# A change to a kernel

A Trainium2 kernel in raw Bass. Each change is traced through the code before it is run; then its result is given, and at the end why.

## The inputs

From the reference program:

~~~python
kernel_name = 'mk_vit_tower_cls_d1_tok_img1024_r4_0a2d14'
~~~

The reference program's inputs, by name, type and shape:

~~~text
x: float32 [64, 3, 96, 96]
cls_tok: float32 [1, 1, 256]
L0_tok_W: float32 [256, 768]
L0_tok_b: float32 [256]
L0_attn_W_key: float32 [256, 256]
L0_attn_W_query: float32 [256, 256]
L0_attn_W_value: float32 [256, 256]
L0_attn_W_proj: float32 [256, 256]
L0_ffn_weight: float32 [256, 256]
L0_ffn_bias: float32 [256]
~~~

## The kernel

This version passes the check below. Parts that the changes do not touch are left out, as marked.

~~~python
from contextlib import ExitStack
import concourse.bass as bass
from concourse import mybir
ACT = mybir.ActivationFunctionType
ALU = mybir.AluOpType
F32 = mybir.dt.float32
F32R = mybir.dt.float32r
BF16 = mybir.dt.bfloat16
F16 = mybir.dt.float16
I32 = mybir.dt.int32
AX_X = mybir.AxisListType.X
IMAGES, CHANNELS, SIDE, PATCH = 64, 3, 96, 16
DIM, HEADS = 256, 16
HEAD = DIM // HEADS
TOKENS = 1 + (SIDE // PATCH) ** 2
PER_GROUP = 3
ROWS = PER_GROUP * TOKENS
GROUPS = -(-IMAGES // PER_GROUP)
PATCH_DIM = CHANNELS * PATCH * PATCH
CHUNKS = PATCH_DIM // 128
HALVES = DIM // 128
EPS = 1e-5
FP8_MAX = 448.0
SCORE_SCALE = (DIM ** -0.5) ** 2 * HEAD ** -0.5
ONES = 1.0 / (DIM ** -0.5) ** 2
MASKED = -(2.0 ** 100)
MASK_ROW = 64
PAIRS = GROUPS // 2
# ... lines 29 to 34 stand in the diff
        def sb(name, shape, dt=F32):
            return ctx.enter_context(nc.sbuf_tensor(name, shape, dt))
        def sem(name):
            return ctx.enter_context(nc.semaphore(name))
        w_tok_sb = sb("w_tok_sb", [128, CHUNKS, DIM])
        w_tok_high = sb("w_tok_high", [128, CHUNKS, DIM], F32R)
# ... lines 41 to 46 stand in the diff
        parity_sb = sb("parity_sb", [128, 2])
        aux_keys_sb = sb("aux_keys_sb", [AUX, HEADS, ROWS])
        aux_keys_bf = sb("aux_keys_bf", [AUX, HEADS, ROWS], BF16)
        aux_queries_sb = sb("aux_queries_sb", [AUX, ROWS])
        aux_bf = sb("aux_bf", [AUX, ROWS], BF16)
        minus_half = sb("minus_half", [128, 1])
# ... lines 53 to 58 stand in the diff
        x_sb = [sb(f"x_sb{p}", [128, CHUNKS, ROWS]) for p in range(2)]
        x_high = [sb(f"x_high{p}", [128, CHUNKS, ROWS], F32R) for p in range(2)]
        x_low = [sb(f"x_low{p}", [128, CHUNKS, ROWS], F32R) for p in range(2)]
        stats = [sb(f"stats{p}", [ROWS, 6]) for p in range(2)]
        mean_var = [sb(f"mean_var{p}", [ROWS, 2]) for p in range(2)]
        var_eps = [sb(f"var_eps{p}", [ROWS, 1]) for p in range(2)]
# ... lines 65 to 70 stand in the diff
        k_low = [sb(f"k_low{p}", [128, HALVES, ROWS], F32R) for p in range(2)]
        q_full = sb("q_full", [128, HALVES, 2, ROWS])
        q_high = [sb(f"q_high{p}", [128, HALVES, 2, ROWS], F32R) for p in range(2)]
        q_low = [sb(f"q_low{p}", [128, HALVES, 2, ROWS], F32R) for p in range(2)]
        v_parts = [sb(f"v_parts{p}", [ROWS, HEADS, PARTS, VW], BF16) for p in range(2)]
        v_rest = sb("v_rest", [ROWS, HEADS, HEAD])
        row_max = sb("row_max", [ROWS, HEADS])
        probs = sb("probs", [ROWS, HEADS, ROWS])
        probs_high = sb("probs_high", [ROWS, HEADS, ROWS], F16)
        probs_low = sb("probs_low", [ROWS, HEADS, ROWS], F16)
# ... lines 81 to 87 stand in the diff
        amax_all = sb("amax_all", [128, 2])
        amax_inv = sb("amax_inv", [128, 2])
        fp8_scale = sb("fp8_scale", [128, 2])
        fp8_unscale = sb("fp8_unscale", [128, 2])
        unscale = sb("unscale", [128, 1])
        w_t = sb("w_t", [128, HALVES * DIM])
        w_magic = sb("w_magic", [128, HALVES * DIM])
        w_sum = sb("w_sum", [128, HALVES * DIM])
        w_fp8 = sb("w_fp8", [128, HALVES, DIM], BF16)
        y_scaled = [sb(f"y_scaled{p}", [ROWS, 2 * DIM]) for p in range(2)]
        y_clip = [sb(f"y_clip{p}", [ROWS, 2 * DIM]) for p in range(2)]
        y_magic = [sb(f"y_magic{p}", [ROWS, 2 * DIM]) for p in range(2)]
        y_sum = [sb(f"y_sum{p}", [ROWS, 2 * DIM]) for p in range(2)]
        y_fp8 = [sb(f"y_fp8{p}", [ROWS, 2, DIM], BF16) for p in range(2)]
        y_fp8_t = [sb(f"y_fp8_t{p}", [128, 4, 112], BF16) for p in range(2)]
        ffn = [sb(f"ffn{p}", [ROWS, 2, DIM], BF16) for p in range(2)]
        result = [sb(f"result{p}", [ROWS, 2, DIM]) for p in range(2)]
        bank = [ctx.enter_context(nc.psum_tensor(f"bank{b}", [128, 512], F32)) for b in range(4)]
        scores = [ctx.enter_context(nc.psum_tensor(f"scores{b}", [128, 2, 512], F32)) for b in range(2)]
        x_loaded = [sem(f"x_loaded{p}") for p in range(2)]
        w_tok_loaded = [sem(f"w_tok_loaded{part}") for part in range(2)]
        row_terms_loaded = sem("row_terms_loaded")
        masks_loaded = sem("masks_loaded")
        consts_loaded = sem("consts_loaded")
        qkv_weights_loaded = sem("qkv_weights_loaded")
        late_weights_loaded = sem("late_weights_loaded")
        w_ffn_loaded = sem("w_ffn_loaded")
        row_add_ready = sem("row_add_ready")
        w_high_ready, w_low_ready = sem("w_high_ready"), sem("w_low_ready")
# ... lines 117 to 122 stand in the diff
        k_high_ready = sem("k_high_ready")
        masks_ready = sem("masks_ready")
        ident_ready = sem("ident_ready")
        tok_done, h_added, stats_done, aggr_done, eps_added, rstd_ready, ln_ready = [
            sem(n) for n in ("tok_done", "h_added", "stats_done", "aggr_done", "eps_added", "rstd_ready", "ln_ready")]
        t1_done, t1_copied, q_done, k_done, v_done, q_copied, k_copied, v_copied = [
            sem(n) for n in ("t1_done", "t1_copied", "q_done", "k_done", "v_done", "q_copied", "k_copied", "v_copied")]
        scores_done, max_ready, mt_done, shift_high, shift_ready, shifted_done, exp_done = [
            sem(n) for n in ("scores_done", "max_ready", "mt_done", "shift_high", "shift_ready", "shifted_done", "exp_done")]
        pv_done, sum_inverted, attn_ready, t2_done, t2_copied, proj_done, h2_added = [
            sem(n) for n in ("pv_done", "sum_inverted", "attn_ready", "t2_done", "t2_copied", "proj_done", "h2_added")]
        stats2_done, aggr2_done, eps2_added, rstd2_ready, normed_ready, amax_ready = [
            sem(n) for n in ("stats2_done", "aggr2_done", "eps2_added", "rstd2_ready", "normed_ready", "amax_ready")]
        col_ready, col_turned, one_ready, row_ready, amax_spread = [
            sem(n) for n in ("col_ready", "col_turned", "one_ready", "row_ready", "amax_spread")]
        scale_step, w_step, w_ready, x_scale_ready = [
            sem(n) for n in ("scale_step", "w_step", "w_ready", "x_scale_ready")]
        y_scaled_done, y_clipped, y_exponent, y_magic_done, y_summed, y_rounded = [
            sem(n) for n in ("y_scaled_done", "y_clipped", "y_exponent", "y_magic_done", "y_summed", "y_rounded")]
        y_turned, y_t_copied, ffn_done, ffn_ready, result_ready = [
            sem(n) for n in ("y_turned", "y_t_copied", "ffn_done", "ffn_ready", "result_ready")]
        stored = [sem(f"stored{p}") for p in range(2)]
        def groups(n):
            return min(n, GROUPS) if isinstance(n, int) else n
        def wait(eng, semaphore, n):
            if not isinstance(n, int) or n > 0:
                eng.wait_ge(semaphore, n)
        def runs(i, lead):
            return not isinstance(i, int) or 0 <= i + lead < GROUPS
        def pass_one(eng, step, after={}):
            for i in range(-3, 3):
                step(i, i % 2)
                if i in after:
                    after[i]()
            with eng.Fori(3, GROUPS - 4, 2) as i:
                step(i, 1)
                step(i + 1, 0)
            for i in range(GROUPS - 3, GROUPS + 2):
                step(i, i % 2)
        def pass_two(eng, step):
            for u in range(3):
                step(u, u % 2, 0)
            with eng.Fori(3, 8, 2) as u:
                step(u, 1, 0)
                step(u + 1, 0, 0)
            step(9, 1, 0)
            step(10, 0, 1)
# ... lines 170 to 173 left out
        def _(sp):
# ... lines 175 to 184 left out
            sp.dma_start(w_q_sb[:, :, :], w_q).then_inc(qkv_weights_loaded, 16)
            sp.dma_start(w_k_sb[:, :, :], w_k).then_inc(qkv_weights_loaded, 16)
            sp.dma_start(w_v_sb[:, :, :], w_v).then_inc(qkv_weights_loaded, 16)
            sp.dma_start(aux_queries_sb[:, :], aux_queries).then_inc(masks_loaded, 16)
            sp.dma_start(aux_keys_sb[:, :, :], aux_keys).then_inc(masks_loaded, 16)
            sp.dma_start(ffn_bias_sb[:, :], ffn_bias).then_inc(late_weights_loaded, 16)
            sp.dma_start(w_proj_sb[:, :, :], w_proj).then_inc(late_weights_loaded, 16)
# ... lines 192 to 201 left out
                else:
                    sp.dma_start(out_rows[2 * u * ROWS:(2 * u + 1) * ROWS, :], result[p][:, 0, :]).then_inc(stored[p], 16)
                    new = IMAGES * TOKENS - (GROUPS - 1) * ROWS
                    sp.dma_start(out_rows[(GROUPS - 1) * ROWS:IMAGES * TOKENS, :],
                                 result[p][ROWS - new:ROWS, 1, :]).then_inc(stored[p], 16)
            pass_two(sp, store)
            sp.wait_ge(stored[0], 6 * 32)
            sp.wait_ge(stored[1], 5 * 32)
        @block.tensor
# ... lines 211 to 217 stand in the diff
                mm.then_inc(t1_done, 1)
            def turn_max(g):
                pe.wait_ge(max_ready, 2 * g + 2)
                wait(pe, h2_added, g - 1)
                pe.transpose(bank[1][0:HEADS, 0:ROWS], row_max[:, :], ident_sb[0:ROWS, 0:ROWS]).then_inc(mt_done, 1)
            def patches(g, p):
                pe.wait_ge(x_low_ready, g + 1)
                wait(pe, k_copied, g - 1)
                products = [(x_high[p], w_tok_high), (x_high[p], w_tok_low), (x_low[p], w_tok_high)]
                for c in range(CHUNKS):
                    for n, (xs, ws) in enumerate(products):
                        mm = pe.matmul(bank[2][0:ROWS, 0:DIM], xs[:, c, :], ws[:, c, :],
                                       start=(c == 0 and n == 0), stop=(c == CHUNKS - 1 and n == 2))
                mm.then_inc(tok_done, 1)
            def weighted_values(g, p):
                pe.wait_ge(v_parts_ready, g + 1)
                for b, out_bank in ((0, 3), (1, 0)):
                    pe.wait_ge(probs_low_ready, 2 * g + 1 + b)
                    if b == 0:
                        pe.wait_ge(v_copied, groups(g + 2))
                    else:
                        pe.wait_ge(t1_copied, groups(g + 3))
                    for s in range(8):
                        head = SLOT_HEAD[b * 8 + s]
                        at = (head // 8 * 4 + head % 4) * PARTS * VW
                        for part in (probs_high, probs_low):
                            mm = pe.matmul(bank[out_bank][0:ROWS, at:at + PARTS * VW], part[:, b * 8 + s, :],
                                           v_parts[p][:, head, :, :], start=(part is probs_high), stop=(part is probs_low))
                    mm.then_inc(pv_done, 1)
            def queries_and_keys(g):
                pe.wait_ge(t1_copied, g + 1)
                for w, b, done in ((w_q_sb, 1, q_done), (w_k_sb, 2, k_done)):
                    if b == 1:
                        wait(pe, shift_ready, g)
                    else:
                        wait(pe, h_added, groups(g + 2))
                    for half in range(HALVES):
                        for c in range(HALVES):
                            mm = pe.matmul(bank[b][:, half * ROWS:(half + 1) * ROWS],
                                           w[:, c, half * 128:(half + 1) * 128], ln_t[:, c, :],
# ... lines 258 to 267 stand in the diff
                for c in range(HALVES):
                    mm = pe.transpose(bank[0][:, c * 112:c * 112 + ROWS], attn[:, c * 8:(c + 1) * 8, :],
                                      ident_sb[0:ROWS, 0:ROWS])
                mm.then_inc(t2_done, 1)
            def shifted_scores(g, p):
                pe.wait_ge(shift_ready, g + 1)
                pe.wait_ge(q_low_ready, g + 1)
                products = [(k_high[p], q_high[p]), (k_high[p], q_low[p]), (k_low[p], q_high[p])]
                for b in range(2):
                    for s in range(8):
                        pe.matmul(scores[b][0:ROWS, s // 4, (s % 4) * ROWS:(s % 4 + 1) * ROWS],
                                  aux_keys_bf[:, b * 8 + s, :], aux_bf[:, :],
                                  start=(s % 4 == 0), stop=False, skip_group_check=True)
                    for half in range(HALVES):
                        for n, (ks, qs) in enumerate(products):
                            for j in range(2):
                                r = 32 * (2 * b + j)
                                mm = pe.matmul(scores[b][0:ROWS, j, half * 2 * ROWS:(half + 1) * 2 * ROWS],
                                               ks[r:r + 32, half, :], qs[r:r + 32, half, :, :],
# ... lines 287 to 297 stand in the diff
                pe.wait_ge(k_copied, g + 1)
                for b in range(2):
                    wait(pe, exp_done, 2 * g - 1 + b)
                    for j in range(2):
                        pe.matmul(scores[b][0:ROWS, j, 0:4 * ROWS], aux_bf[MASK_ROW:AUX, :],
                                  aux_keys_bf[MASK_ROW:AUX, 0:4, :], start=True, stop=False, skip_group_check=True)
                    for half in range(HALVES):
                        for j in range(2):
                            r = 32 * (2 * b + j)
                            mm = pe.matmul(scores[b][0:ROWS, j, half * 2 * ROWS:(half + 1) * 2 * ROWS],
                                           q_plain[r:r + 32, half, :], k_parity[r:r + 32, half, :, :],
# ... lines 309 to 318 stand in the diff
                    weighted_values(i - 1, 1 - p)
                if runs(i, 1):
                    queries_and_keys(i + 1)
                if runs(i, -1):
                    turn_attention(i - 1)
                if runs(i, 0):
                    shifted_scores(i, p)
                if runs(i, 1):
# ... lines 327 to 337 stand in the diff
                pe.wait_ge(y_rounded, u + 1)
                turned = bank[p][:, :].bitcast(BF16)
                for k in range(2):
                    for c in range(HALVES):
                        s = (2 * k + c) * 112
                        mm = pe.transpose(turned[:, s:s + ROWS], y_fp8[p][:, k, c * 128:(c + 1) * 128],
                                          ident_bf[0:ROWS, 0:ROWS])
                mm.then_inc(y_turned, 1)
                pe.wait_ge(y_t_copied, u + 1)
                wait(pe, ffn_ready, u - 1)
                for k in range(2):
                    for c in range(HALVES):
# ... lines 350 to 369 stand in the diff
        @block.scalar
        def _(act):
            def round_patches(g, p):
                act.wait_ge(x_loaded[p], (g // 2 + 1) * 16 if isinstance(g, int) else (g + 2 - p) * 8)
                wait(act, tok_done, g - 1)
                act.activation(x_high[p][:, :, :], x_sb[p][:, :, :], ACT.Copy).then_inc(x_high_ready, 1)
# ... lines 376 to 383 stand in the diff
                wait(act, q_low_ready, g)
                src = bank[1][:, 0:HALVES * ROWS].rearrange("p (c t) -> p c t", c=2)
                act.activation(q_plain[:, :, :], src, ACT.Copy)
                for e in range(2):
                    ins = act.activation(q_full[:, :, e, :], src, ACT.Copy, scale=parity_sb[:, e:e + 1])
                ins.then_inc(q_copied, 1)
            def round_values(g, p):
                act.wait_ge(v_done, g + 1)
                wait(act, pv_done, 2 * g - 2)
                act.activation(v_parts[p][:, :, 0, 0:HEAD], bank[3][0:ROWS, 0:DIM].rearrange("p (h d) -> p h d", h=HEADS),
                               ACT.Copy).then_inc(v_high_ready, 1)
# ... lines 395 to 401 stand in the diff
                    act.wait_ge(shifted_done, 2 * g + 1 + b)
                    wait(act, probs_low_ready, 2 * g - 1 + b)
                    wait(act, pv_done, 2 * g - 1 + b)
                    for dst in (probs, probs_high):
                        ins = act.activation(dst[:, b * 8:(b + 1) * 8, :].rearrange("p (j s) t -> p j (s t)", j=2),
                                             scores[b][0:ROWS, :, 0:4 * ROWS], ACT.Exp)
                    ins.then_inc(exp_done, 1)
            def step(i, p):
                if runs(i, 1):
# ... lines 411 to 416 stand in the diff
                    copy_attn_t(i - 1)
                if runs(i, 0):
                    exponentials(i)
                if runs(i, 1):
                    round_values(i + 1, 1 - p)
            def scale_pair(u, p):
                wait(act, y_clipped, u - 1)
                act.activation(y_scaled[p][:, :], normed[:, bass.ds(u * 2, 2), :].rearrange("p g d -> p (g d)"),
                               ACT.Copy, scale=fp8_scale[0:ROWS, 1:2]).then_inc(y_scaled_done, 1)
            def copy_turned(u, p):
                act.wait_ge(y_turned, u + 1)
                wait(act, ffn_done, u - 1)
                turned = bank[p][:, :].bitcast(BF16)[:, 0:448].rearrange("p (s t) -> p s t", s=4)
                act.activation(y_fp8_t[p][:, :, 0:ROWS], turned[:, :, 0:ROWS], ACT.Copy).then_inc(y_t_copied, 1)
            def convert_constants():
                act.wait_ge(consts_loaded, 32)
                act.activation(ident_bf[:, :], ident_sb[:, :], ACT.Copy).then_inc(ident_ready, 1)
                act.wait_ge(masks_loaded, 32)
# ... lines 435 to 440 stand in the diff
                    act.wait_ge(w_tok_loaded[part], 16)
                    act.activation(w_tok_high[:, cs, :], w_tok_sb[:, cs, :], ACT.Copy).then_inc(w_high_ready, 1)
            pass_one(act, step, {-3: round_tok_weights, -2: convert_constants})
            act.wait_ge(x_scale_ready, 1)
            for u in range(2):
                scale_pair(u, u)
            def scale_ahead(u, p, last):
                if not isinstance(u, int) or u + 2 < PAIRS:
                    scale_pair(u + 2, p)
                copy_turned(u, p)
# ... lines 451 to 456 stand in the diff
            for p in range(2):
                pool.memset(v_parts[p][:, :, :, HEAD:VW], 0.0).then_inc(v_zeroed, 1)
            pool.wait_ge(v_zeroed, 2)
            for p in range(2):
                pool.memset(v_parts[p][:, :, 0, HEAD:VW], ONES).then_inc(pool_consts, 1)
            pool.wait_ge(pool_consts, 5)
            def inverse_deviation(g, q, aggr, added, ready):
                pool.wait_ge(aggr, g + 1)
                pool.tensor_tensor(var_eps[q][:, :], mean_var[q][:, 1:2], eps_col[0:ROWS, :], ALU.add).then_inc(added, 1)
                pool.wait_ge(added, g + 1)
                pool.tensor_tensor(rstd[q][:, :], var_eps[q][:, :], minus_half[0:ROWS, :], ALU.pow).then_inc(ready, 1)
            def low_patches(g, p):
                pool.wait_ge(x_high_ready, g + 1)
# ... lines 470 to 475 stand in the diff
                pool.tensor_tensor(q_low[p][:, :, :, :], q_full[:, :, :, :], q_high[p][:, :, :, :].bitcast(F32),
                                   ALU.subtract).then_inc(q_low_ready, 1)
            def low_values(g, p):
                pool.wait_ge(v_middle_ready, g + 1)
                pool.tensor_tensor(v_parts[p][:, :, 2, 0:HEAD], v_rest[:, :, :], v_parts[p][:, :, 1, 0:HEAD],
                                   ALU.subtract).then_inc(v_parts_ready, 1)
            def low_probs(g):
                for b in range(2):
                    pool.wait_ge(exp_done, 2 * g + 1 + b)
                    wait(pool, pv_done, 2 * g - 1 + b)
                    part = slice(b * 8, (b + 1) * 8)
# ... lines 487 to 504 stand in the diff
                wait(pool, y_turned, u - 1)
                pool.tensor_tensor(y_fp8[p][:, :, :].rearrange("p g d -> p (g d)"), y_sum[p][:, :], y_magic[p][:, :],
                                   ALU.subtract).then_inc(y_rounded, 1)
            def add_residual(u, p):
                pool.wait_ge(ffn_ready, u + 1)
                wait(pool, stored[p], (u // 2) * 32 if isinstance(u, int) else (u - p) * 16)
                pool.tensor_tensor(result[p][:, :, :], ffn[p][:, :, :], h[:, bass.ds(u * 2, 2), :], ALU.add).then_inc(result_ready, 1)
            def round_and_add(u, p, last):
                round_pair(u, p)
                if not isinstance(u, int) or u > 1:
                    add_residual(u - 2, p)
            pool.wait_ge(h2_kept, GROUPS)
            pass_two(pool, round_and_add)
            for u in range(PAIRS - 2, PAIRS):
                add_residual(u, u % 2)
        @block.vector
        def _(dve):
            def split_max(g):
                dve.wait_ge(mt_done, g + 1)
                wait(dve, shifted_done, 2 * g)
                dve.tensor_copy(aux_bf[0:HEADS, :], bank[1][0:HEADS, 0:ROWS]).then_inc(shift_high, 1)
# ... lines 526 to 531 stand in the diff
                dve.tensor_tensor(tok[0][:, :], bank[2][0:ROWS, 0:DIM], row_add_sb[:, :], ALU.add).then_inc(h_added, 1)
            def token_statistics(g):
                dve.wait_ge(row_add_ready, 1)
                dve.wait_ge(h_added, g + 1)
                dve.tensor_copy(h[:, bass.ds(g, 1), :].rearrange("p g d -> p (g d)"), tok[0][:, :]).then_inc(h_kept, 1)
                dve.bn_stats(stats[0][:, :], tok[0][:, :]).then_inc(stats_done, 1)
                dve.wait_ge(row_add_ready, 1)
                dve.wait_ge(stats_done, g + 1)
                dve.bn_aggr(mean_var[0][:, :], stats[0][:, :]).then_inc(aggr_done, 1)
            def layernorm(g):
                dve.wait_ge(rstd_ready, g + 1)
                wait(dve, t1_done, g)
                dve.tensor_scalar(ln[:, :], tok[0][:, :], mean_var[0][:, 0:1], rstd[0][:, 0:1],
                                  ALU.subtract, ALU.mult).then_inc(ln_ready, 1)
            def split_keys(g, p):
                dve.wait_ge(k_done, g + 1)
                wait(dve, scores_done, 2 * g)
                wait(dve, shifted_done, 2 * g - 2)
                src = bank[2][:, 0:HALVES * ROWS].rearrange("p (c t) -> p c t", c=2)
                dve.tensor_copy(k_high[p][:, :, :], src).then_inc(k_high_ready, 1)
                for e in range(2):
                    dve.tensor_scalar(k_parity[:, :, e, :], src, parity_sb[:, e:e + 1], None, ALU.mult)
                dve.wait_ge(k_high_ready, g + 1)
                dve.tensor_tensor(k_low[p][:, :, :], src, k_high[p][:, :, :].bitcast(F32), ALU.subtract).then_inc(k_copied, 1)
# ... lines 556 to 558 left out
            def middle_values(g, p):
                dve.wait_ge(v_high_ready, g + 1)
                wait(dve, v_parts_ready, g)
                dve.tensor_tensor(v_rest[:, :, :], bank[3][0:ROWS, 0:DIM].rearrange("p (h d) -> p h d", h=HEADS),
                                  v_parts[p][:, :, 0, 0:HEAD], ALU.subtract).then_inc(v_copied, 1)
                dve.wait_ge(v_copied, g + 1)
                dve.tensor_copy(v_parts[p][:, :, 1, 0:HEAD], v_rest[:, :, :]).then_inc(v_middle_ready, 1)
            def maxima(g):
                wait(dve, mt_done, g)
# ... lines 568 to 572 left out
            def add_attention(g):
                dve.wait_ge(proj_done, g + 1)
                dve.wait_ge(h_kept, g + 1)
                wait(dve, normed_ready, g)
                hg = h[:, bass.ds(g, 1), :].rearrange("p g d -> p (g d)")
                dve.tensor_tensor(tok[1][:, :], bank[1][0:ROWS, 0:DIM], hg, ALU.add).then_inc(h2_added, 1)
# ... lines 579 to 587 left out
            def second_layernorm(g):
                dve.wait_ge(rstd2_ready, g + 1)
                ng = normed[:, bass.ds(g, 1), :].rearrange("p g d -> p (g d)")
                dve.tensor_scalar(ng, tok[1][:, :], mean_var[1][:, 0:1], rstd[1][:, 0:1], ALU.subtract, ALU.mult).then_inc(normed_ready, 1)
                dve.wait_ge(normed_ready, g + 1)
                dve.tensor_reduce(group_amax[:, bass.ds(g, 1)], ng, AX_X, ALU.max, apply_absolute_value=True).then_inc(amax_ready, 1)
            def divide_by_sum(g):
                for b, src_bank in ((0, 3), (1, 0)):
                    dve.wait_ge(pv_done, 2 * g + 1 + b)
                    dst = weighted[:, :, :].rearrange("p (f b q) d -> p f b q d", f=2, b=2)[:, :, b]
                    src = bank[src_bank][0:ROWS, 0:8 * PARTS * VW].rearrange("p (h n d) -> p h d n", h=8, n=PARTS)
                    for f in range(2):
                        ins = dve.tensor_reduce(dst[:, f], src[:, f * 4:(f + 1) * 4], AX_X, ALU.add)
# ... lines 601 to 604 left out
                wait(dve, t2_done, g)
# ... lines 606 to 608 left out
            def step(i, p):
                if runs(i, 2):
                    tokens(i + 2)
                if runs(i, 0):
                    split_max(i)
                if runs(i, -1):
                    divide_by_sum(i - 1)
                if runs(i, 2):
                    token_statistics(i + 2)
                if runs(i, -2):
                    second_statistics(i - 2)
                if runs(i, 1):
                    split_keys(i + 1, 1 - p)
                if runs(i, 2):
# ... lines 623 to 640 stand in the diff
                dve.wait_ge(scale_step, 4 * n + 1)
                dve.reciprocal(amax_inv[:, n:n + 1], amax_all[:, n:n + 1]).then_inc(scale_step, 1)
                dve.wait_ge(scale_step, 4 * n + 2)
                dve.tensor_scalar(fp8_scale[:, n:n + 1], amax_inv[:, n:n + 1], FP8_MAX, FP8_MAX, ALU.mult, ALU.min).then_inc(scale_step, 1)
                dve.wait_ge(scale_step, 4 * n + 3)
                dve.reciprocal(fp8_unscale[:, n:n + 1], fp8_scale[:, n:n + 1]).then_inc(scale_step, 1)
                dve.wait_ge(scale_step, 4 * n + 4)
            def fp8_exponent(magic, value, done):
                dve.tensor_scalar(magic.bitcast(I32), value.bitcast(I32), 0x7F800000, None, ALU.bitwise_and).then_inc(done, 1)
# ... lines 650 to 652 left out
            def largest_weight():
                for part in range(2):
                    cs = slice(part * CHUNKS // 2, (part + 1) * CHUNKS // 2)
                    dve.wait_ge(w_high_ready, part + 1)
                    dve.tensor_tensor(w_tok_low[:, cs, :], w_tok_sb[:, cs, :], w_tok_high[:, cs, :].bitcast(F32),
                                      ALU.subtract).then_inc(w_low_ready, 1)
                dve.wait_ge(row_terms_loaded, 32)
                dve.tensor_tensor(row_add_sb[:, :], row_add_sb[:, :], row_pos_sb[:, :], ALU.add).then_inc(row_add_ready, 1)
                dve.wait_ge(row_add_ready, 1)
                dve.wait_ge(w_ffn_loaded, 16)
# ... lines 663 to 676 stand in the diff
                fp8_magic(w_magic[:, :], w_step)
                dve.wait_ge(w_step, 4)
                dve.tensor_tensor(w_sum[:, :], w_t[:, :], w_magic[:, :], ALU.add).then_inc(w_step, 1)
                dve.wait_ge(w_step, 5)
                dve.tensor_tensor(w_fp8[:, :, :].rearrange("p c d -> p (c d)"), w_sum[:, :], w_magic[:, :],
                                  ALU.subtract).then_inc(w_ready, 1)
            def clip_pair(u, p):
                dve.wait_ge(y_scaled_done, u + 1)
                wait(dve, y_summed, u - 1)
                dve.tensor_scalar(y_clip[p][:, :], y_scaled[p][:, :], FP8_MAX, -FP8_MAX, ALU.min, ALU.max).then_inc(y_clipped, 1)
            def exponents(u, p):
                dve.wait_ge(y_clipped, u + 1)
                wait(dve, y_rounded, u - 1)
# ... lines 690 to 693 left out
            def add_magic(u, p):
                dve.wait_ge(y_magic_done, u + 1)
                dve.tensor_tensor(y_sum[p][:, :], y_clip[p][:, :], y_magic[p][:, :], ALU.add).then_inc(y_summed, 1)
            def unscale_group(u, p, k):
                if k == 0:
                    dve.wait_ge(ffn_done, u + 1)
                    wait(dve, result_ready, u - 1)
                ins = dve.scalar_tensor_tensor(out=ffn[p][:, k, :], in0=scores[p][0:ROWS, 0, k * DIM:(k + 1) * DIM],
                                               scalar=unscale[0:ROWS, 0:1], in1=ffn_bias_sb[:, :],
# ... lines 703 to 712 stand in the diff
            for u in range(2):
                clip_pair(u, u)
            for u in range(1):
                exponents(u, u)
                magic_numbers(u, u)
                add_magic(u, u)
            def round_and_unscale(u, p, last):
                peeled = isinstance(u, int)
                if not last:
# ... lines 722 to 735 left out
def _positions(np):
    d = DIM // 2
# ... lines 738 to 754 left out
def kernel(**inputs):
# ... lines 756 to 761 left out
    rows = np.zeros((IMAGES, TOKENS, PATCH_DIM), np.float32)
    rows[:, 1:] = patches.reshape(IMAGES, TOKENS - 1, PATCH_DIM)
    starts = [min(g * PER_GROUP, IMAGES - PER_GROUP) for g in range(GROUPS)]
    x = np.stack([rows[s:s + PER_GROUP].reshape(ROWS, CHUNKS, 128).transpose(2, 1, 0) for s in starts])
# ... lines 766 to 787 left out
    args.append(nc.dram_tensor("out", (IMAGES, TOKENS, DIM), F32, kind="ExternalOutput").ap())
    vit_block(nc, *args)
    return run_bass_kernel_spmd(nc, [arrays], core_ids=[0]).results[0]["out"]
~~~

## The check

Each version is built for the chip and then run in the instruction-level simulator with its race detector on. The run must end, and the outputs must be finite and agree with the reference within bounds. A version can fail by a data race, a semaphore race, a deadlock, NaN or inf, wrong values, a read of memory that it has not written, or a refusal by the build. The simulator fills memory that was never written with NaN and refuses most reads of bytes that still belong to an earlier tile.

## Change 1, to the kernel above

~~~diff
--- before.py
+++ after.py
@@ -29,6 +29,7 @@
 AUX = MASK_ROW + TOKENS + PER_GROUP
 VW = HEAD + 1
 PARTS = 3
+WARM_UP = 15
 def vit_block(nc, x, w_tok, row_add, row_pos, w_q, w_k, w_v, w_proj, w_ffn, ffn_bias,
               ident, parity, aux_keys, aux_queries, out):
     with ExitStack() as ctx:
@@ -41,6 +42,8 @@
         w_tok_low = sb("w_tok_low", [128, CHUNKS, DIM], F32R)
         w_q_sb, w_k_sb, w_v_sb, w_proj_sb, w_ffn_sb = [
             sb(f"{n}_sb", [128, HALVES, DIM]) for n in ("w_q", "w_k", "w_v", "w_proj", "w_ffn")]
+        w_v_high, w_v_low, w_proj_high, w_proj_low = [
+            sb(n, [128, HALVES, DIM], F32R) for n in ("w_v_high", "w_v_low", "w_proj_high", "w_proj_low")]
         row_add_sb, row_pos_sb, ffn_bias_sb = [sb(f"{n}_sb", [ROWS, DIM]) for n in ("row_add", "row_pos", "ffn_bias")]
         ident_sb = sb("ident_sb", [128, 128])
         ident_bf = sb("ident_bf", [128, 128], BF16)
@@ -53,6 +56,7 @@
         eps_col = sb("eps_col", [128, 1])
         tok = [sb(f"tok{k}", [ROWS, DIM]) for k in range(2)]
         one_row = sb("one_row", [1, 128])
+        warm = sb("warm", [128, 4 * ROWS], BF16)
         h = sb("h", [ROWS, GROUPS, DIM])
         normed = sb("normed", [ROWS, GROUPS, DIM])
         group_amax = sb("group_amax", [ROWS, GROUPS])
@@ -65,6 +69,8 @@
         rstd = [sb(f"rstd{p}", [ROWS, 1]) for p in range(2)]
         ln = sb("ln", [ROWS, DIM])
         ln_t = sb("ln_t", [128, HALVES, ROWS])
+        ln_high = sb("ln_high", [128, HALVES, ROWS], F32R)
+        ln_low = sb("ln_low", [128, HALVES, ROWS], F32R)
         q_plain = sb("q_plain", [128, HALVES, ROWS], F32R)
         k_parity = sb("k_parity", [128, HALVES, 2, ROWS], F32R)
         k_high = [sb(f"k_high{p}", [128, HALVES, ROWS], F32R) for p in range(2)]
@@ -81,7 +87,8 @@
         weighted = sb("weighted", [ROWS, HEADS, VW])
         inv_sum = sb("inv_sum", [ROWS, HEADS])
         attn = sb("attn", [ROWS, HEADS, HEAD])
-        attn_t = sb("attn_t", [128, HALVES, ROWS])
+        attn_high = sb("attn_high", [128, HALVES, ROWS], F32R)
+        attn_low = sb("attn_low", [128, HALVES, ROWS], F32R)
         amax_col = sb("amax_col", [128, 2])
         amax_one = sb("amax_one", [1, 2])
         amax_row = sb("amax_row", [1, 2, 128])
@@ -117,6 +124,8 @@
         x_high_ready, x_low_ready = sem("x_high_ready"), sem("x_low_ready")
         q_high_ready, q_low_ready, v_high_ready, v_rest_ready, v_middle_ready, v_parts_ready, probs_low_ready, pv_summed = [
             sem(n) for n in ("q_high_ready", "q_low_ready", "v_high_ready", "v_rest_ready", "v_middle_ready", "v_parts_ready", "probs_low_ready", "pv_summed")]
+        ln_low_ready, attn_low_ready, v_weights_high, v_weights_ready, proj_weights_high, proj_weights_ready, warm_ready = [
+            sem(n) for n in ("ln_low_ready", "attn_low_ready", "v_weights_high", "v_weights_ready", "proj_weights_high", "proj_weights_ready", "warm_ready")]
         h_kept, h2_kept = sem("h_kept"), sem("h2_kept")
         pool_consts = sem("pool_consts")
         v_zeroed = sem("v_zeroed")
@@ -211,7 +220,7 @@
         def _(pe):
             def turn_layernorm(g):
                 pe.wait_ge(ln_ready, g + 1)
-                wait(pe, t2_copied, g - 2)
+                wait(pe, attn_low_ready, g - 2)
                 for c in range(HALVES):
                     mm = pe.transpose(bank[0][:, c * 112:c * 112 + ROWS], ln[:, c * 128:(c + 1) * 128],
                                       ident_sb[0:ROWS, 0:ROWS])
@@ -258,10 +267,15 @@
                                            start=(c == 0), stop=(c == HALVES - 1))
                     mm.then_inc(done, 1)
             def values(g):
+                if isinstance(g, int) and g == 0:
+                    pe.wait_ge(v_weights_ready, 1)
+                pe.wait_ge(ln_low_ready, g + 1)
                 wait(pe, pv_summed, 2 * g - 3)
-                for c in range(HALVES):
-                    mm = pe.matmul(bank[3][0:ROWS, 0:DIM], ln_t[:, c, :], w_v_sb[:, c, :],
-                                   start=(c == 0), stop=(c == HALVES - 1))
+                products = [(ln_high, w_v_high), (ln_high, w_v_low), (ln_low, w_v_high)]
+                for n, (ls, ws) in enumerate(products):
+                    for c in range(HALVES):
+                        mm = pe.matmul(bank[3][0:ROWS, 0:DIM], ls[:, c, :], ws[:, c, :],
+                                       start=(c == 0 and n == 0), stop=(c == HALVES - 1 and n == 2))
                 mm.then_inc(v_done, 1)
             def turn_attention(g):
                 pe.wait_ge(attn_ready, g + 1)
@@ -287,11 +301,13 @@
                                                start=False, stop=(half == 1 and n == 2), skip_group_check=True)
                     mm.then_inc(shifted_done, 1)
             def output_projection(g):
-                pe.wait_ge(t2_copied, g + 1)
+                pe.wait_ge(attn_low_ready, g + 1)
                 wait(pe, q_copied, groups(g + 3))
-                for c in range(HALVES):
-                    mm = pe.matmul(bank[1][0:ROWS, 0:DIM], attn_t[:, c, :], w_proj_sb[:, c, :],
-                                   start=(c == 0), stop=(c == HALVES - 1))
+                products = [(attn_high, w_proj_high), (attn_high, w_proj_low), (attn_low, w_proj_high)]
+                for n, (xs, ws) in enumerate(products):
+                    for c in range(HALVES):
+                        mm = pe.matmul(bank[1][0:ROWS, 0:DIM], xs[:, c, :], ws[:, c, :],
+                                       start=(c == 0 and n == 0), stop=(c == HALVES - 1 and n == 2))
                 mm.then_inc(proj_done, 1)
             def plain_scores(g):
                 pe.wait_ge(q_copied, g + 1)
@@ -309,10 +325,10 @@
                                            start=False, stop=(half == 1), skip_group_check=True)
                     mm.then_inc(scores_done, 1)
             def step(i, p):
-                if runs(i, 1):
-                    turn_layernorm(i + 1)
                 if runs(i, 2):
                     patches(i + 2, p)
+                if runs(i, 1):
+                    turn_layernorm(i + 1)
                 if runs(i, 0):
                     turn_max(i)
                 if runs(i, -1):
@@ -327,11 +343,14 @@
                     values(i + 1)
                 if runs(i, -1):
                     output_projection(i - 1)
+                if isinstance(i, int) and i == -1:
+                    spread_weights_amax()
                 if runs(i, 1):
                     plain_scores(i + 1)
-            def spread_amax(n, rows):
+            def turn_amax(n, rows):
                 pe.wait_ge(col_ready, n + 1)
                 pe.transpose(scores[0][0:1, 0, 0:rows], amax_col[0:rows, n:n + 1], ident_sb[0:rows, 0:rows]).then_inc(col_turned, 1)
+            def spread_amax(n):
                 pe.wait_ge(row_ready, n + 1)
                 pe.matmul(scores[1][:, 0, 0:1], amax_row[:, n, :], one_row[:, 0:1], start=True, stop=True).then_inc(amax_spread, 1)
             def ffn_pair(u, p, last):
@@ -350,20 +369,26 @@
                         mm = pe.matmul(scores[p][0:ROWS, 0, k * DIM:(k + 1) * DIM], y_fp8_t[p][:, 2 * k + c, 0:ROWS],
                                        w_fp8[:, c, :], start=(c == 0), stop=(c == HALVES - 1))
                 mm.then_inc(ffn_done, 1)
+            def turn_weights_amax():
+                turn_amax(0, 128)
+                pe.wait_ge(qkv_weights_loaded, 48)
             def spread_weights_amax():
-                pe.wait_ge(pool_consts, 5)
-                spread_amax(0, 128)
+                spread_amax(0)
                 pe.wait_ge(scale_step, 1)
-                pe.wait_ge(qkv_weights_loaded, 48)
                 pe.wait_ge(masks_ready, 2)
+            def await_projection_weights():
+                pe.wait_ge(proj_weights_ready, 1)
                 pe.wait_ge(ident_ready, 1)
-            def await_projection_weights():
-                pe.wait_ge(late_weights_loaded, 32)
+            pe.wait_ge(warm_ready, 1)
+            for n in range(WARM_UP):
+                pe.matmul(bank[0][0:ROWS, 0:4 * ROWS], warm[:, 0:ROWS], warm[:, :], start=True, stop=True)
+            pe.wait_ge(pool_consts, 5)
             pe.wait_ge(consts_loaded, 32)
             pe.wait_ge(w_high_ready, 2)
             pe.wait_ge(w_low_ready, 2)
-            pass_one(pe, step, {-2: spread_weights_amax, -1: await_projection_weights})
-            spread_amax(1, ROWS)
+            pass_one(pe, step, {-2: turn_weights_amax, -1: await_projection_weights})
+            turn_amax(1, ROWS)
+            spread_amax(1)
             pe.wait_ge(x_scale_ready, 1)
             pe.wait_ge(w_ready, 1)
             pass_two(pe, ffn_pair)
@@ -376,8 +401,9 @@
             def copy_ln_t(g):
                 act.wait_ge(t1_done, g + 1)
                 wait(act, v_done, g)
-                act.activation(ln_t[:, :, :], bank[0][:, 0:224].rearrange("p (c t) -> p c t", c=2)[:, :, 0:ROWS],
-                               ACT.Copy).then_inc(t1_copied, 1)
+                src = bank[0][:, 0:224].rearrange("p (c t) -> p c t", c=2)[:, :, 0:ROWS]
+                act.activation(ln_high[:, :, :], src, ACT.Copy)
+                act.activation(ln_t[:, :, :], src, ACT.Copy).then_inc(t1_copied, 1)
             def copy_queries(g, p):
                 act.wait_ge(q_done, g + 1)
                 wait(act, scores_done, 2 * g)
@@ -395,7 +421,7 @@
             def copy_attn_t(g):
                 act.wait_ge(t2_done, g + 1)
                 wait(act, proj_done, g)
-                act.activation(attn_t[:, :, :], bank[0][:, 0:224].rearrange("p (c t) -> p c t", c=2)[:, :, 0:ROWS],
+                act.activation(attn_high[:, :, :], bank[0][:, 0:224].rearrange("p (c t) -> p c t", c=2)[:, :, 0:ROWS],
                                ACT.Copy).then_inc(t2_copied, 1)
             def exponentials(g):
                 for b in range(2):
@@ -411,6 +437,8 @@
                     copy_ln_t(i + 1)
                 if runs(i, 3):
                     round_patches(i + 3, 1 - p)
+                if isinstance(i, int) and i == -1:
+                    round_value_weights()
                 if runs(i, 1):
                     copy_queries(i + 1, 1 - p)
                 if runs(i, -1):
@@ -435,6 +463,11 @@
                 act.activation(aux_bf[:, :], aux_queries_sb[:, :], ACT.Copy).then_inc(masks_ready, 1)
                 act.activation(aux_keys_bf[:, :, :], aux_keys_sb[:, :, :], ACT.Copy).then_inc(masks_ready, 1)
                 act.wait_ge(pool_consts, 5)
+                act.wait_ge(late_weights_loaded, 32)
+                act.activation(w_proj_high[:, :, :], w_proj_sb[:, :, :], ACT.Copy).then_inc(proj_weights_high, 1)
+            def round_value_weights():
+                act.wait_ge(qkv_weights_loaded, 48)
+                act.activation(w_v_high[:, :, :], w_v_sb[:, :, :], ACT.Copy).then_inc(v_weights_high, 1)
             def round_tok_weights():
                 for part in range(2):
                     cs = slice(part * CHUNKS // 2, (part + 1) * CHUNKS // 2)
@@ -451,6 +484,7 @@
             pass_two(act, scale_ahead)
         @block.gpsimd
         def _(pool):
+            pool.memset(warm[:, :], 0.0).then_inc(warm_ready, 1)
             pool.memset(minus_half[:, :], -0.5).then_inc(pool_consts, 1)
             pool.memset(one_row[:, :], 1.0).then_inc(pool_consts, 1)
             pool.memset(eps_col[:, :], EPS).then_inc(pool_consts, 1)
@@ -470,6 +504,10 @@
                 wait(pool, tok_done, g - 1)
                 pool.tensor_tensor(x_low[p][:, :, :], x_sb[p][:, :, :], x_high[p][:, :, :].bitcast(F32),
                                    ALU.subtract).then_inc(x_low_ready, 1)
+            def low_layernorm(g):
+                pool.wait_ge(t1_copied, g + 1)
+                pool.tensor_tensor(ln_low[:, :, :], ln_t[:, :, :], ln_high[:, :, :].bitcast(F32),
+                                   ALU.subtract).then_inc(ln_low_ready, 1)
             def low_queries(g, p):
                 pool.wait_ge(q_high_ready, g + 1)
                 wait(pool, shifted_done, 2 * g - 2)
@@ -487,18 +525,26 @@
                     pool.tensor_tensor(probs_low[:, part, :], probs[:, part, :], probs_high[:, part, :],
                                        ALU.subtract).then_inc(probs_low_ready, 1)
             def step(i, p):
+                if runs(i, 3):
+                    low_patches(i + 3, 1 - p)
+                if runs(i, 1):
+                    low_layernorm(i + 1)
                 if runs(i, 2):
                     inverse_deviation(i + 2, 0, aggr_done, eps_added, rstd_ready)
                 if runs(i, -2):
                     inverse_deviation(i - 2, 1, aggr2_done, eps2_added, rstd2_ready)
-                if runs(i, 3):
-                    low_patches(i + 3, 1 - p)
+                if isinstance(i, int) and i == -1:
+                    low_weights()
                 if runs(i, 1):
                     low_queries(i + 1, 1 - p)
                 if runs(i, 0):
                     low_probs(i)
                 if runs(i, 1):
                     low_values(i + 1, 1 - p)
+            def low_weights():
+                pool.wait_ge(v_weights_high, 1)
+                pool.tensor_tensor(w_v_low[:, :, :], w_v_sb[:, :, :], w_v_high[:, :, :].bitcast(F32),
+                                   ALU.subtract).then_inc(v_weights_ready, 1)
             pass_one(pool, step)
             def round_pair(u, p):
                 pool.wait_ge(y_summed, u + 1)
@@ -526,6 +572,10 @@
                 dve.wait_ge(shift_high, g + 1)
                 dve.tensor_tensor(aux_bf[32:32 + HEADS, :], bank[1][0:HEADS, 0:ROWS], aux_bf[0:HEADS, :],
                                   ALU.subtract).then_inc(shift_ready, 1)
+            def low_attention(g):
+                dve.wait_ge(t2_copied, g + 1)
+                dve.tensor_tensor(attn_low[:, :, :], bank[0][:, 0:224].rearrange("p (c t) -> p c t", c=2)[:, :, 0:ROWS],
+                                  attn_high[:, :, :].bitcast(F32), ALU.subtract).then_inc(attn_low_ready, 1)
             def tokens(g):
                 dve.wait_ge(tok_done, g + 1)
                 wait(dve, ln_ready, g)
@@ -623,18 +673,23 @@
                     layernorm(i + 2)
                 if runs(i, 1):
                     round_queries(i + 1, 1 - p)
+                if runs(i, -1):
+                    low_attention(i - 1)
                 if runs(i, -2):
                     second_layernorm(i - 2)
+                if isinstance(i, int) and i in inside:
+                    inside[i]()
                 if runs(i, -1):
                     add_attention(i - 1)
                 if runs(i, 1):
                     maxima(i + 1)
                     middle_values(i + 1, 1 - p)
-            def spread_amax(n, rows):
+            def single_amax(n, rows):
                 dve.wait_ge(col_turned, n + 1)
                 dve.tensor_reduce(amax_one[:, n:n + 1], scores[0][0:1, 0, 0:rows], AX_X, ALU.max).then_inc(one_ready, 1)
                 dve.wait_ge(one_ready, n + 1)
                 dve.tensor_scalar(amax_row[:, n, :], one_row[:, :], amax_one[:, n:n + 1], None, ALU.mult).then_inc(row_ready, 1)
+            def spread_amax(n):
                 dve.wait_ge(amax_spread, n + 1)
                 dve.tensor_scalar(amax_all[:, n:n + 1], scores[1][:, 0, 0:1], 1e-12, None, ALU.max).then_inc(scale_step, 1)
             def make_scale(n):
@@ -663,14 +718,21 @@
                 dve.tensor_reduce(amax_col[:, 0:1], w, AX_X, ALU.max, apply_absolute_value=True).then_inc(col_ready, 1)
                 dve.wait_ge(consts_loaded, 32)
                 dve.wait_ge(pool_consts, 5)
+            def largest_weight_row():
+                single_amax(0, 128)
             def spread_largest_weight():
-                spread_amax(0, 128)
+                spread_amax(0)
                 dve.wait_ge(masks_ready, 2)
-            def quantize_weights():
+            def low_projection_weights():
+                dve.wait_ge(proj_weights_high, 1)
+                dve.tensor_tensor(w_proj_low[:, :, :], w_proj_sb[:, :, :], w_proj_high[:, :, :].bitcast(F32),
+                                  ALU.subtract).then_inc(proj_weights_ready, 1)
+            def scale_weights():
                 make_scale(0)
                 dve.tensor_scalar(w_t[:, :], w, fp8_scale[:, 0:1], FP8_MAX, ALU.mult, ALU.min).then_inc(w_step, 1)
                 dve.wait_ge(w_step, 1)
                 dve.tensor_scalar(w_t[:, :], w_t[:, :], -FP8_MAX, None, ALU.max).then_inc(w_step, 1)
+            def quantize_weights():
                 dve.wait_ge(w_step, 2)
                 fp8_exponent(w_magic[:, :], w_t[:, :], w_step)
                 dve.wait_ge(w_step, 3)
@@ -703,10 +765,12 @@
                                                op0=ALU.mult, op1=ALU.add)
                 if k == 1:
                     ins.then_inc(ffn_ready, 1)
-            pass_one(dve, step, {-3: largest_weight, -2: spread_largest_weight, 0: quantize_weights})
+            inside = {-1: spread_largest_weight, 0: scale_weights, 1: quantize_weights}
+            pass_one(dve, step, {-3: largest_weight, -2: largest_weight_row, -1: low_projection_weights})
             dve.wait_ge(amax_ready, GROUPS)
             dve.tensor_reduce(amax_col[0:ROWS, 1:2], group_amax[:, :], AX_X, ALU.max).then_inc(col_ready, 1)
-            spread_amax(1, ROWS)
+            single_amax(1, ROWS)
+            spread_amax(1)
             make_scale(1)
             dve.tensor_tensor(unscale[:, :], fp8_unscale[:, 1:2], fp8_unscale[:, 0:1], ALU.mult).then_inc(x_scale_ready, 1)
             dve.wait_ge(x_scale_ready, 1)
~~~

### Trace

1. Hunks in order.
   - `WARM_UP = 15`.
   - New SBUF: `w_v_high/low`, `w_proj_high/low` (F32R), `warm` (BF16), `ln_high/low`, and `attn_high/low` replacing `attn_t`. Seven new semaphores.
   - PE: `turn_layernorm` now waits on `attn_low_ready` (bank 0). `values` (bank 3) and `output_projection` (bank 1) use three F32R products. `patches` (bank 2) moves first. The amax turn and spread are split (`scores[0]`, `scores[1]`). Warm-up matmuls go into bank 0, and start-up waits move.
   - ACT: `copy_ln_t` writes two buffers, `copy_attn_t` writes `attn_high`, and the V and projection weights are rounded.
   - Pool: `warm` memset, `low_layernorm`, `low_weights`, and `low_patches` moved first.
   - DVE: `low_attention`, `low_projection_weights`, split amax, and the `inside` callbacks at steps -1, 0 and 1.

2. Space. ROWS is 111. Growth per partition is 4×2048 + 888 + 2×888 + 888 = 11,744 bytes. The large printed buffers reach about 192.5 kB with it: 45,056 for `h` and `normed`, 16,384 for the four `y_*` pairs, 15,984 for x, 18,432 for token weights, and the rest. The Trainium skill's SBUF page gives about 208 KiB usable. There is space.

3. Operand legality. `low_attention` runs on DVE with one PSUM input and one SBUF input at partition 0. Pool's new operations touch only SBUF. `values` has a stationary operand of 128×111 and a moving operand of 128×256, writing 256 fp32 columns of one bank. The warm-up writes 4×111 = 444 columns, under 512, with both operands BF16. Every F32R operand is written as F32R by ACT, DVE or Pool. All are legal.

4. Is `ln_high` complete when read? Its activation has no increment; the next one carries `.then_inc(t1_copied, 1)`. The skill says the ScalarE queue is strict FIFO, but queue order alone is not a data fence. The increment, however, sits on a later ACT engine instruction that reads the same bank, and the `q_plain` write before `q_copied` has the same form. `low_layernorm` waits `t1_copied, g + 1`; PE waits `ln_low_ready, g + 1`. Completion in that FIFO order carries `ln_high` to both.

5. May ACT overwrite `ln_high` and `ln_t` for g = 5 too early? `wait(act, v_done, g)` needs 5, so values(4) is done. values(4) had waited `ln_low_ready` 5, so Pool had finished reading both buffers. The q and k matmuls of group 4 precede values(4), and the skill says matmuls complete in program order. `ln_low` is rewritten only after `t1_copied` 6, behind that same `v_done` 5. This closes.

6. Bank 0, middle step i = 5.
   - turn_layernorm(6) waits `attn_low_ready` 4, so low_attention(3) is over. Bank 0's last writer was turn_attention(3) in step 4.
   - low_attention follows `t2_copied`, so the ACT read is also over, and ACT and DVE never read the bank together.
   - weighted_values(4) into bank 0 waits `t1_copied` 7, so copy_ln_t(6) is done.
   - turn_attention(4) waits `attn_ready` 5. low_attention(4) waits `t2_copied` 5, and turn_layernorm(7) waits `attn_low_ready` 5.
   
   No PE write overlaps a read.

7. `attn_high` and `attn_low`. copy_attn_t(4) waits `proj_done` 4, so projection(3) is done; it waited `attn_low_ready` 4, so DVE's read of `attn_high` ended too. low_attention(4) writes `attn_low` behind `t2_copied` 5, which carries that `proj_done` 4. Safe.

8. Does the new order form a cycle? Step i = 5.
   - PE patches(7) needs `x_low_ready` 8 (Pool step 4) and `k_copied` 6 (DVE step 4). turn_layernorm(6) needs `ln_ready` 7 (DVE step 4).
   - ACT copy_ln_t(6) follows, then round_patches(8) with `tok_done` 7 from PE step 4. Pool low_patches(8), low_layernorm(6) and inverse_deviation(7) need only these and DVE's statistics, which need `tok_done` 8 from patches(7).
   - PE queries_and_keys(6) needs split_max(5) and tokens(7), both early on DVE. ACT copy_queries(6) then feeds round_queries(6).
   - turn_attention(4), ACT copy_attn_t(4) and low_attention(4) follow. PE projection(4) then lets add_attention(4) run. maxima(6) waits for plain_scores(6), whose `exp_done` 11 and 12 come from exponentials(5).
   
   values(6) needs `pv_summed` 9, given by divide_by_sum(4) before low_attention. No edge points backward.

9. Bank 3 for values(1), where `2 * g - 3` is -1 and no wait is issued. PE step 0 has already waited `shift_ready` 1 in queries_and_keys(1). split_max(0) follows middle_values(0) on DVE, and middle_values(0) waits `v_high_ready` 1 and itself on `v_copied`. Both readers have finished.

10. Start-up.
    - PE runs the warm-up after `warm_ready`; `warm` is fully memset. In step -2 patches(0) gives `tok_done` 1, then turn_amax(0) uses `ident_sb` after `consts_loaded` 32.
    - DVE finishes layernorm(0) and runs single_amax(0), with `one_row` covered by `pool_consts` 5.
    - PE step -1: values(0) waits `v_weights_ready`. ACT rounds `w_v_sb` before copy_queries(0); Pool low_weights comes before low_queries(0), so it does not wait on queries.
    - PE spread_amax(0) follows. DVE reads it after round_queries(0) and before maxima(0). `scale_step` 1 then releases plain_scores(0), so both `scores` tensors have been read before being overwritten.

11. Moved waits. `masks_ready` 2 is waited on by PE before plain_scores(0) and by DVE in step -1 before split_max(0). `qkv_weights_loaded` 48 precedes queries(0). `late_weights_loaded` 32 is now on ACT and reaches DVE and PE through `proj_weights_high` and `proj_weights_ready`, so `ffn_bias_sb` is still covered. SP's lines before these loads are left out; nothing printed makes them depend on ACT beyond round_patches(1). DVE gives `proj_weights_ready` after its step -1, whose last needs, plain_scores(0) and values(0), PE issues before awaiting.

12. Counters. `scale_step` is 1 from the spread, then 2, 3 and 4; n = 1 starts at 5 as `4 * n + 1` expects. `w_step` is 2 after scale_weights in step 0, then 3, 4 and 5 in step 1. `inside` is bound before `pass_one`, and in the `Fori` the index is no int. The callbacks run once each.

13. Tail and values. At i = 22, low_attention(21) still gets `t2_copied` 22, and projection(21) waits `q_copied` 22 through `groups`. turn_amax(1) waits `col_ready` 2, after all `amax_ready`. The products high·high + high·low + low·high leave out only low·low, and bank start and stop flags fall on the first and last matmul.

14. Weighing: no fault was found. The riskiest new access is DVE's late read of bank 0 in `low_attention`, closed by `wait(pe, attn_low_ready, g - 2)`. What remains is the unseen SP order. The forecast is a pass.

Verdict before the run: it passes the check (chance of passing: 88 in 100).

### Result

The version failed with a data race.

~~~text
PsumBankConflict: PSUM bank conflict (core 0): PE WRITE(bank2) and the earlier DVE READ(bank2) both use PSUM bank 2, partitions 0-31, and nothing orders them: the earlier instruction is DVE instruction #5 and engine PE is only synchronized with DVE instructions through #4.
Prior Instruction I-2202 : DVE TensorTensor wait:S[tok_done]>=1 out=[dt.float32@tok0_set:[[256, 111], [1, 256]]] in=[dt.float32@bank2_set:[[512, 111], [1, 256]], dt.float32@row_add_sb_set:[[256, 111], [1, 256]]] op=AluOpType.add  update:S[h_added]++1
Current Instruction I-202 :  PE Matmult wait:S[x_low_ready]>=2 out=[dt.float32@bank2_set:[[512, 111], [1, 256]]] in=[dt.float32r@w_tok_high_set:[[1536, 128], [1, 256]], dt.float32r@x_high1_set:[[666, 128], [1, 111]]] start_tensor_calc=True stop_tensor_calc=False tile_size=(128, 128) tile_position=(0, 0) 
~~~

## Trying a fix

PE's group-1 patch matmul (`x_high1`, `x_low_ready` >= 2) writes `bank2` while `tokens(0)` may still read it: its add waits `tok_done` >= 1 and raises `h_added` to 1. In `patches(1)`, `wait(pe, k_copied, g - 1)` is a wait for 0, so none is issued. Formerly `turn_layernorm(0)` stood before `patches(1)` in step -1, and its `ln_ready` >= 1 followed that read. Moving `patches(i + 2, p)` first removed this cover. From group 2 on, `k_copied` >= g - 1 covers it, as DVE runs `tokens(g - 1)` before `split_keys(g - 2)` in one step. A repair must order `patches(g)` after `h_added` g; a wait inside `patches` keeps the new order. The printed writers of banks 0, 1 and 3 show no like gap.

~~~diff
--- before.py
+++ after.py
@@ -233,4 +233,5 @@
                 pe.wait_ge(x_low_ready, g + 1)
                 wait(pe, k_copied, g - 1)
+                wait(pe, h_added, g)
                 products = [(x_high[p], w_tok_high), (x_high[p], w_tok_low), (x_low[p], w_tok_high)]
                 for c in range(CHUNKS):
~~~

`patches(1)` now waits for `h_added` 1, raised by the very read in the message; group 0 still issues no wait. `tokens(g - 1)` waits only for `tok_done` g from the previous `patches` and for `ln_ready` g - 1, which DVE's own earlier `layernorm` raises, and the increment to g + 1 needs this `patches` itself, so neither a cycle nor a semaphore race arises. The remaining risk is a second fault hidden by this early one, in start-up or in the left-out lines. Chance of passing: 88 in 100.

The patched version passed the check.

The run confirms that the bank 2 order was the only fault that the check found; the patched version was not run on a chip. `wait(pe, h_added, g)` cures it, and the change stays whole. It gives up only the unsafe overlap of `patches(1)` with `tokens(0)`. From group 2 on the wait is spare, since `k_copied` g - 1 already implies it. Nothing printed asks for another mend.

## Why change 1 failed

The rule is that two engines on one PSUM bank and quadrant must be ordered; the Trainium skill's PSUM page gives it.

Before the change `ln_ready` was not the only cover. After step -2 `spread_weights_amax` waited `row_ready` 1 and `scale_step` 1, which DVE raised after its own step -2. Pool's old step -2 ran `inverse_deviation(0, ...)`, behind `aggr_done` 1, before `low_patches(1)`, so `x_low_ready` 2 itself carried the order. The change moves the two PE waits behind `patches(1)` and puts `low_patches` first. PE's latest tie to DVE is then `col_ready` 1, raised just before `tokens(0)`.

A chip would be exposed: the matmul may overwrite group 0's tokens before they are read, or collide with the read (not run).

The trace in hindsight. Steps 8 and 10 fell short. Step 8 tested the new order only at i = 5, and for cycles, where `patches(7)` has a real `k_copied` 6. Step 10 walked the start-up but went from `turn_amax(0)`, run just after step -2, to `values(0)` in step -1, past `patches(1)`, now the first thing PE does in that step. No step asked what orders the first reuse of bank 2, though step 1 had listed "`patches` (bank 2) moves first" and "`low_patches` moved first".

Putting g = 1 into the guarded wait, and then looking back along PE for the latest awaited DVE increment, needed printed lines only. Step 9 did this for bank 3's dropped wait.

Step 14 therefore named the wrong riskiest access and looked to SP's order for the remaining risk. Step 4 also leaned partly on `q_plain` having the same form, which is not proof.

To carry over. When a block moves ahead of another on any engine, or a callback's waits move later, substitute the first trips into the moved block's guarded waits. Where one vanishes (`g - 1` = 0), find an earlier wait that covers, directly or through another engine, the last access to the bank by another engine.
